# A change to a kernel

A Trainium2 kernel in Tile. Each change is traced through the code before it is run; then its result is given, and at the end why.

## The inputs

From the reference program:

~~~python
kernel_name = 'mk_gnn_preln_d1_gnn_r8_ca77dd'
_drawn_inputs = setup_inputs
def setup_inputs(seed: int=0):
    np.random.seed(seed)
    _w = jnp.asarray
    def _rec_inputs():
        import jax
        import jax.numpy as jnp
        _gk = jax.random.key(seed)
        x = -0.000202 + 1 * jax.random.normal(jax.random.fold_in(_gk, 1), (6250, 128), jnp.float32)
        src = jax.random.randint(jax.random.fold_in(_gk, 2), (200000,), 0, 6250, jnp.int32)
        dst = jnp.minimum((6250 * jax.random.uniform(jax.random.fold_in(_gk, 3), (200000,)) ** 2.0).astype(jnp.int32), 49999)
        _o = jnp.argsort(dst, stable=True)
        src = src[_o]
        dst = dst[_o]
        edge_attr_20 = jax.random.uniform(jax.random.fold_in(_gk, 11), (200000, 20), jnp.float32, 0.0, 1)
        edge_weight1 = jax.random.uniform(jax.random.fold_in(_gk, 13), (200000, 1), jnp.float32, 0.0, 1)
        return (x, src, dst, edge_attr_20, edge_weight1)
    x, src, dst, edge_attr_20, edge_weight1 = _rec_inputs()
    def _L0_gnn_setup():
        import jax, jax.numpy as jnp
        import numpy as np
        N_ATOMS = 6250
        N_PAIRS = 200000
        F = 128
        NF = 128
        RBF = 20
        LOG2 = float(np.log(2.0))
        def shifted_softplus(x):
            return jax.nn.softplus(x) - LOG2
        key = jax.random.key(seed)
        ks = jax.random.split(key, 12)
        inv = lambda n: 1.0 / np.sqrt(n)
        return {'atomic_embedding': jax.random.normal(ks[0], (N_ATOMS, F), jnp.float32), 'pair_indices': jax.random.randint(ks[1], (2, N_PAIRS), 0, N_ATOMS, jnp.int32), 'f_ij': jax.random.uniform(ks[2], (N_PAIRS, RBF), jnp.float32), 'f_ij_cutoff': jax.random.uniform(ks[3], (N_PAIRS, 1), jnp.float32), 'W_in': jax.random.normal(ks[4], (F, NF), jnp.float32) * inv(F), 'W_f1': jax.random.normal(ks[5], (RBF, NF), jnp.float32) * inv(RBF), 'b_f1': jnp.zeros((NF,), jnp.float32), 'W_f2': jax.random.normal(ks[6], (NF, NF), jnp.float32) * inv(NF), 'b_f2': jnp.zeros((NF,), jnp.float32), 'W_o1': jax.random.normal(ks[7], (NF, F), jnp.float32) * inv(NF), 'b_o1': jnp.zeros((F,), jnp.float32), 'W_o2': jax.random.normal(ks[8], (F, F), jnp.float32) * inv(F), 'b_o2': jnp.zeros((F,), jnp.float32)}
    _L0_gnn_all = _L0_gnn_setup()
    _L0_gnn_in = {k: v for k, v in _L0_gnn_all.items() if k in ('W_in', 'W_f1', 'b_f1', 'W_f2', 'b_f2', 'W_o1', 'b_o1', 'W_o2', 'b_o2')}
    del _L0_gnn_all
    return {'x': x, 'src': src, 'dst': dst, 'edge_attr_20': edge_attr_20, 'edge_weight1': edge_weight1, 'L0_gnn_W_in': _L0_gnn_in['W_in'], 'L0_gnn_W_f1': _L0_gnn_in['W_f1'], 'L0_gnn_b_f1': _L0_gnn_in['b_f1'], 'L0_gnn_W_f2': _L0_gnn_in['W_f2'], 'L0_gnn_b_f2': _L0_gnn_in['b_f2'], 'L0_gnn_W_o1': _L0_gnn_in['W_o1'], 'L0_gnn_b_o1': _L0_gnn_in['b_o1'], 'L0_gnn_W_o2': _L0_gnn_in['W_o2'], 'L0_gnn_b_o2': _L0_gnn_in['b_o2']}
def setup_inputs(seed=0):
    import zlib
    import numpy as np
    out = dict(_drawn_inputs(seed))
    spreads = {'L0_gnn_b_f1': (0.0, 0.1),
     'L0_gnn_b_f2': (0.0, 0.1),
     'L0_gnn_b_o1': (0.0, 0.1),
     'L0_gnn_b_o2': (0.0, 0.1)}
    factors = {}
    for name, (base, spread) in spreads.items():
        noise = np.random.default_rng([zlib.crc32(name.encode()), seed]).standard_normal(out[name].shape)
        drawn = base * np.exp(spread * noise) if base else spread * noise
        out[name] = jnp.asarray(drawn.astype(out[name].dtype))
    for name, factor in factors.items():
        out[name] = (out[name] * factor).astype(out[name].dtype)
    return out
~~~

## The kernel

This version passes the check below.

~~~python
from contextlib import ExitStack
import concourse.bass as bass
import concourse.tile as tile
from concourse import mybir
from concourse._compat import with_exitstack
F32 = mybir.dt.float32
BF16 = mybir.dt.bfloat16
I32 = mybir.dt.int32
I16 = mybir.dt.int16
F16 = mybir.dt.float16
AF = mybir.ActivationFunctionType
ALU = mybir.AluOpType
AX = mybir.AxisListType
PSUM = bass.MemoryType.PSUM
DRAM = bass.MemoryType.DRAM
SP = mybir.EngineType.SP
EPS = 1e-5
P = 128
SC = 1024
SEG = 512
DENSE_RATE = 2.2
PREP_GAP = 18
WIN = 42
NR = 3 * WIN
NACC = 4
EARLY_N = 256
@with_exitstack
def tile_gnn(ctx: ExitStack, tc: tile.TileContext, x, fB, cT, srcT, srcr, dstr, win_, wf1, wf2, bias, bo1c, wo1,
             wo2, consts, ident, out, n_edges):
    nc = tc.nc
    N = out.shape[0]
    NP = x.shape[0]
    NB, RB, BE = fB.shape
    EP = NB * BE
    KF = 6 * RB
    K1 = KF + 3
    FE = RB * BE // P
    NSC = EP // SC
    HALF = NSC // 2
    NCH = -(-n_edges // P)
    NQ = -(-NCH // 4)
    NPT = NP // P
    groups = node_groups(NP)
    tgroups = [(g * 512, min(4, (NP - g * 512) // P)) for g in range(-(-NP // 512))]
    NG = len(groups)
    caps = base_caps(NP, NSC)
    ACC_R = NP + P
    ZR = 10 if ACC_R % 10 == 0 else 1
    K1_END, K2_END, K3_END = 0, 8, 64
    Z2, Z3 = (0, 0, 1, 1, 1), (4, 6, 8, 10, 11)
    CE = min(128, EP // P)
    spread = big(NSC)
    rounds, dense_units = dense_plan(NQ, NCH, NP, NG) if spread else ([], {})
    dense_slot = {q: (k, j) for k, qs in enumerate(rounds) for j, q in enumerate(qs)}
    order = {}
    for q in range(NQ):
        if q not in dense_slot:
            for c in range(min(4, NCH - 4 * q)):
                order[4 * q + c] = len(order)
    RET = max(120, len(order) - 48)
    cp = ctx.enter_context(tc.tile_pool(name="cp", bufs=1))
    dp = ctx.enter_context(tc.tile_pool(name="dp", bufs=1, space=DRAM))
    ld = ctx.enter_context(tc.tile_pool(name="ld", bufs=3))
    wk = ctx.enter_context(tc.tile_pool(name="wk", bufs=2))
    sp_ = ctx.enter_context(tc.tile_pool(name="sp", bufs=4))
    ps = ctx.enter_context(tc.tile_pool(name="ps", bufs=2, space=PSUM))
    accs = []
    for k in range(NACC):
        a_ = dp.tile([ACC_R, P], F32, name=f"acc{k}")
        accs.append(a_)
    tab = dp.tile([NP * 3, P], BF16, name="tab")
    reld = dp.tile([NSC, SC], BF16, name="reld")
    src16 = dp.tile([NSC, SC], I16, name="src16")
    fsd = dp.tile([NB, 6, RB * BE], BF16, name="fsd")
    con = cp.tile([P, 16], F32, name="con")
    loads = {}
    st = {}
    fst = {}
    idt = cp.tile([P, P], F32, name="idt")
    x_sb = cp.tile([P, NPT, P], F32, name="x_sb")
    win_sb = cp.tile([P, P], F32, name="win_sb")
    w1f = cp.tile([K1, P], F32, name="w1f")
    w2 = cp.tile([P, P], F32, name="w2")
    bf = cp.tile([3, P], F32, name="bf")
    bo2b = cp.tile([P, P], F32, name="bo2b")
    bo1_sb = cp.tile([P, 1], F32, name="bo1_sb")
    srcT_sb = cp.tile([P, EP // P], I32, name="srcT_sb")
    cT_sb = cp.tile([P, EP // P], F32, name="cT_sb")
    wo1_sb = cp.tile([P, P], F32, name="wo1_sb")
    wo2_sb = cp.tile([P, P], F32, name="wo2_sb")
    accT = cp.tile([P, NP], F32, name="accT")
    zero = accT[:, :ACC_R // ZR] if ZR > 1 else cp.tile([P, ACC_R], F32, name="zero")
    iot = cp.tile([P, 512], F16, name="iot")
    rowid = con[:, 0:1]
    wgt = con[:, 1:2]
    wgt2 = con[:, 2:3]
    trash = con[:, 3:4]
    half = con[:, 4:5]
    def zero_piece(eng, k, j, parts=1):
        v = accs[k].rearrange("(p t) f -> p (t f)", p=P).rearrange("p (r e) -> r p e", r=ZR)
        w = ACC_R // ZR // parts
        for h in range(parts):
            eng.dma_start(v[j][:, h * w:(h + 1) * w], zero[:, :w])
    def xt_load(g):
        o, T = groups[g]
        nc.sync.dma_start(x_sb[:, o // P:o // P + T], x[o:o + T * P, :].rearrange("(t p) f -> p t f", p=P))
    pst = {}
    def prep_stat(g):
        o, T = groups[g]
        bn = wk.tile([P, 4, 6], F32, tag="bn", name="bn", bufs=1)
        mv = wk.tile([P, 4, 2], F32, tag="mv", name="mv", bufs=1)
        for t in range(T):
            nc.vector.bn_stats(bn[:, t], x_sb[:, o // P + t])
        for t in range(T):
            nc.vector.bn_aggr(mv[:, t], bn[:, t])
        var = wk.tile([P, 4], F32, tag="var", name="var", bufs=1)
        nc.vector.tensor_scalar(var[:, :T], mv[:, :T, 1], EPS, None, op0=ALU.add)
        pst[g] = {"mv": mv, "var": var}
    def prep_rs0(g):
        T = groups[g][1]
        r0 = wk.tile([P, 4], F32, tag="r0", name="r0", bufs=1)
        nc.scalar.activation(r0[:, :T], pst[g]["var"][:, :T], AF.Ln)
        nc.scalar.activation(r0[:, :T], r0[:, :T], AF.Exp, scale=-0.5)
        pst[g]["r0"] = r0
    def prep_norm(g):
        o, T = groups[g]
        rs = wk.tile([P, 4], F32, tag="rs", name="rs", bufs=1)
        r0 = pst[g]["r0"]
        nc.vector.tensor_tensor(rs[:, :T], r0[:, :T], r0[:, :T], op=ALU.mult)
        nc.vector.tensor_tensor(rs[:, :T], rs[:, :T], pst[g]["var"][:, :T], op=ALU.mult)
        nc.vector.tensor_scalar(rs[:, :T], rs[:, :T], -0.5, 1.5, op0=ALU.mult, op1=ALU.add)
        nc.vector.tensor_tensor(rs[:, :T], rs[:, :T], r0[:, :T], op=ALU.mult)
        xn = wk.tile([P, 4, P], F32, tag="rm", name="xn", bufs=1)
        for t in range(T):
            nc.vector.tensor_scalar(xn[:, t], x_sb[:, o // P + t], pst[g]["mv"][:, t, 0:1], rs[:, t:t + 1],
                                    op0=ALU.subtract, op1=ALU.mult)
        pst[g]["xn"] = xn
    def prep_tp(g):
        T = groups[g][1]
        hps = ps.tile([P, 4, P], F32, tag="W", name="hps")
        for t in range(T):
            nc.tensor.transpose(hps[:, t, :], pst[g]["xn"][:, t, :], idt)
        pst[g]["hps"] = hps
    def prep_relu(g):
        T = groups[g][1]
        h = wk.tile([P, 4, P], F32, tag="h", name="h", bufs=1)
        nc.scalar.activation(h[:, :T], pst[g]["hps"][:, :T], AF.Relu)
        pst[g]["h"] = h
    def prep_mm(g):
        T = groups[g][1]
        xps = ps.tile([P, 4, P], F32, tag="W", name="xps")
        for t in range(T):
            nc.tensor.matmul(xps[:, t, :], pst[g]["h"][:, t, :], win_sb, start=True, stop=True)
        pst[g]["xs"] = xps
    def prep_x1(g):
        T = groups[g][1]
        x3 = wk.tile([P, 4, 3, P], BF16, tag="x3", name="x3", bufs=1)
        nc.scalar.copy(x3[:, :T, 0], pst[g]["xs"][:, :T])
        pst[g]["x3"] = x3
    def prep_rm(g):
        T = groups[g][1]
        rm = wk.tile([P, 4, P], F32, tag="rm", name="rm", bufs=1)
        nc.vector.tensor_tensor(rm[:, :T], pst[g]["xs"][:, :T], pst[g]["x3"][:, :T, 0], op=ALU.subtract)
        pst[g]["rm"] = rm
    def prep_x2(g):
        T = groups[g][1]
        nc.scalar.copy(pst[g]["x3"][:, :T, 1], pst[g]["rm"][:, :T])
    def prep_x3(g):
        o, T = groups[g]
        w = T * P
        x3 = pst[g]["x3"]
        nc.vector.tensor_tensor(x3[:, :T, 2], pst[g]["rm"][:, :T], x3[:, :T, 1], op=ALU.subtract)
        tab_write(g)
    def tab_write(g):
        o, T = groups[g]
        nc.sync.dma_start(tab[o * 3:(o + T * P) * 3, :].rearrange("(t p k) f -> p t k f", t=T, k=3),
                          pst[g]["x3"][:, :T])
        del pst[g]
    def fb_load(b):
        t_ = ld.tile([P, FE], F32, tag="fb", name="fb", bufs=2)
        nc.sync.dma_start(t_, fB[b].rearrange("r e -> (r e)").rearrange("(p e) -> p e", p=P))
        fst[b] = {"f": t_}
    def fb_1(b):
        f3 = wk.tile([P, 3, FE], BF16, tag="f3", name="f3", bufs=2)
        nc.scalar.copy(f3[:, 0], fst[b]["f"])
        fst[b]["f3"] = f3
    def fb_2(b):
        fr = wk.tile([P, FE], F32, tag="fr", name="fr", bufs=1)
        nc.vector.tensor_tensor(fr, fst[b]["f"], fst[b]["f3"][:, 0], op=ALU.subtract)
        fst[b]["fr"] = fr
    def fb_3(b):
        nc.scalar.copy(fst[b]["f3"][:, 1], fst[b]["fr"])
    def fb_4(b):
        f3 = fst[b]["f3"]
        nc.vector.tensor_tensor(f3[:, 2], fst[b]["fr"], f3[:, 1], op=ALU.subtract)
        v = fsd[b].rearrange("g (p e) -> p g e", p=P)
        nc.sync.dma_start(v[:, 0:3], f3[:, 0:1].to_broadcast([P, 3, FE]))
        nc.sync.dma_start(v[:, 3:5], f3[:, 1:2].to_broadcast([P, 2, FE]))
        nc.sync.dma_start(v[:, 5:6], f3[:, 2:3])
        del fst[b]
    def load_sc(s):
        n = min(SC, NQ * SEG - s * SC)
        pp, hh, nh = s % HALF, s // HALF, n // SEG
        top = caps[s]
        ft = fts[s % len(fts)]
        b, o = s * SC // BE, s * SC % BE
        nc.sync.dma_start(ft[:KF, :n], fsd[b].rearrange("g (r e) -> (g r) e", r=RB)[:, o:o + n])
        sb = ld.tile([P, SC], I16, tag="sb", name="sb")
        nc.sync.dma_start(sb[:, :n], src16[s:s + 1, :n].to_broadcast([P, n]))
        rb = ld.tile([NR, SC], BF16, tag="rb", name="rb")
        nc.sync.dma_start(rb[:, :n], reld[s:s + 1, :n].to_broadcast([NR, n]))
        wn = ld.tile([NR, 2, P], BF16, tag="wn", name="wn")
        _, regs = nc.values_load_multi_w_load_instructions(
            base_i[pp:pp + 1, hh, 0:nh], engines=[SP], min_val=0, max_val=top,
            skip_runtime_bounds_check_because="clamped on the chip to [0, top]")
        for j in range(nh):
            nc.sync.dma_start(wn[:, j, :], tab[bass.ds(regs[j] * 3, NR), :])
        loads[s] = (ft, sb, rb, wn)
    def s1_pe(q):
        ft = loads[q // 2][0]
        j = q % 2
        z = ps.tile([P, 512], F32, tag="z", name="z")
        nc.tensor.matmul(z, ws, ft[:K1, j * SEG:(j + 1) * SEG], start=True, stop=True)
        st[q] = {"z": z}
    def s1_exp(q):
        e = wk.tile([P, 512], F32, tag="e", name="e")
        nc.scalar.activation(e, st[q]["z"], AF.Abs)
        nc.scalar.activation(e, e, AF.Exp, scale=-1.0)
        st[q]["e"] = e
    def s1_ln(q):
        l = wk.tile([P, 512], F32, tag="l", name="l")
        nc.scalar.activation(l, st[q]["e"], AF.Ln, bias=half, scale=0.5)
        st[q]["l"] = l
    def s1_oh(q):
        rb = loads[q // 2][2]
        j = q % 2
        oh = wk.tile([NR, 512], BF16, tag="oh", name="oh")
        nc.vector.tensor_scalar(oh, rb[:, j * SEG:(j + 1) * SEG], rowid[:NR], None, op0=ALU.is_equal)
        st[q]["oh"] = oh
    def s1_eq(q):
        if q in dense_slot:
            return
        sb = loads[q // 2][1]
        j = q % 2
        eq = wk.tile([P, 4, P], F32, tag="eq", name="eq", bufs=3)
        nc.vector.tensor_tensor(eq, sb[:, j * SEG:(j + 1) * SEG].rearrange("p (c i) -> p c i", c=4),
                                srcT_sb[:, q * 4:q * 4 + 4].unsqueeze(2).to_broadcast([P, 4, P]), op=ALU.is_equal)
        st[q]["eq"] = eq
    def s1_guard(q):
        a = wk.tile([P, 512], F32, tag="a", name="a")
        nc.vector.scalar_tensor_tensor(a, st[q]["z"], 0.0, st[q]["l"], op0=ALU.max, op1=ALU.add)
        st[q]["a"] = a
    def nchunks(q):
        return min(4, NCH - 4 * q)
    def s2_pe_x(q):
        wn = loads[q // 2][3]
        j = q % 2
        xg = ps.tile([P, 4, P], F32, tag="xg", name="xg", bufs=1)
        for c in range(4):
            nc.tensor.matmul(xg[:, c, :], st[q]["oh"][:, c * P:(c + 1) * P], wn[:, j, :], start=True, stop=True)
        st[q]["xg"] = xg
    def s2_pe_w(q):
        W = ps.tile([P, 4, P], F32, tag="W", name="W")
        nc.tensor.matmul(W.rearrange("p c f -> p (c f)"), ones3[:, :P], b2rep.rearrange("k c f -> k (c f)"),
                         start=True, stop=False)
        for c in range(4):
            nc.tensor.matmul(W[:, c, :], st[q]["a"][:, c * P:(c + 1) * P], w2, start=False, stop=(c == 3))
        st[q]["W"] = W
    def s2_copy(q):
        xc = wk.tile([P, 4, P], F32, tag="xc", name="xc")
        for c in range(4):
            nc.scalar.mul(xc[:, c, :], st[q]["xg"][:, c, :], cT_sb[:, 4 * q + c:4 * q + c + 1])
        st[q]["xc"] = xc
    def s2_m(q):
        m = ms[q % 3]
        nc.vector.tensor_tensor(m[:, :, :P], st[q]["W"], st[q]["xc"], op=ALU.mult)
        st[q]["m"] = m
    def s3_pe(q):
        if q in dense_slot:
            return
        m = st[q]["m"]
        st[q]["p"] = []
        for h in range(2):
            pp = ps.tile([P, 2, 256], F32, tag="P", name="pp")
            for c in range(2):
                k = 2 * h + c
                nc.tensor.matmul(pp[:, c, :129], st[q]["eq"][:, k, :], m[:, k, :129], start=True, stop=True)
            st[q]["p"].append(pp)
    def s3_copy(q, h):
        if q in dense_slot:
            if h == 0:
                s4_part(q, 0)
            return
        if h == 0:
            st[q]["s"] = sp_.tile([P, 4, 132], F32, tag="s", name="s")
        nc.scalar.copy(st[q]["s"][:, 2 * h:2 * h + 2, :129], st[q]["p"][h][:, :, :129])
    def s3_idx(q):
        if q in dense_slot:
            s4_rem(q, 1)
            return
        s = st[q]["s"]
        jf = sp_.tile([P, 4], F32, tag="jf", name="jf")
        if late.get("jg") != q // 8:
            late["jg"] = q // 8
            late["jd"] = sp_.tile([P, 32], F32, tag="jd", name="jd", bufs=2)
            q8 = q // 8 * 32
            n8 = min(32, EP // P - q8)
            nc.vector.tensor_scalar(late["jd"][:, :n8], srcT_sb[:, q8:q8 + n8], trash, None, op0=ALU.subtract)
        jd = late["jd"][:, 4 * (q % 8):4 * (q % 8) + 4]
        ji = sp_.tile([P, 4], I32, tag="ji", name="ji")
        nc.vector.scalar_tensor_tensor(jf, s[:, :, 128], wgt2, jd, op0=ALU.is_lt, op1=ALU.mult)
        nc.vector.tensor_scalar(ji, jf, trash, None, op0=ALU.add)
        st[q]["ji"] = ji
    def acc_of(k):
        if k < K1_END:
            return 0
        if k < K2_END:
            return k % 2
        if k < K3_END:
            return k % 3
        if k < RET:
            return k % 4
        return 1 + k % 3
    def s4_part(q, k):
        r_, j = dense_slot[q]
        if j == 0 and k == 0:
            parts[r_] = wk.tile([P, 8, 3, P], BF16, tag="parts", name="parts")
            sfs[r_] = wk.tile([P, 8], F32, tag="sf", name="sf")
        src_ = st[q]["m"][:, :, :P] if k == 0 else st[q]["rem"]
        nc.scalar.copy(parts[r_][:, 4 * j:4 * j + 4, k], src_)
    def s4_rem(q, k):
        r_, j = dense_slot[q]
        pt = parts[r_][:, 4 * j:4 * j + 4]
        if k == 1:
            rem = wk.tile([P, 4, P], F32, tag="rem", name="rem", bufs=1)
            nc.vector.tensor_tensor(rem, st[q]["m"][:, :, :P], pt[:, :, 0], op=ALU.subtract)
            nc.vector.tensor_copy(sfs[r_][:, 4 * j:4 * j + 4], srcT_sb[:, 4 * q:4 * q + 4])
            st[q]["rem"] = rem
        else:
            nc.vector.tensor_tensor(pt[:, :, 2], st[q]["rem"], pt[:, :, 1], op=ALU.subtract)
            del st[q]
    def unit_oh(u):
        r_, b, d = u
        w = min(512, NP - b * 512)
        oh = wk.tile([P, 512], BF16, tag="doh", name="doh", bufs=6)
        nc.vector.tensor_scalar(oh[:, :w], iot[:, :w], float(512 * b), sfs[r_][:, d:d + 1], op0=ALU.add,
                                op1=ALU.is_equal)
        dst_[u] = oh
    def unit_mm(u):
        r_, b, d = u
        w = min(512, NP - b * 512)
        if d == 0:
            dst_["dn"] = ps.tile([P, 512], F32, tag="dn", name="dn", bufs=1)
        oh = dst_.pop(u)
        for k in range(3):
            nc.tensor.matmul(dst_["dn"][:, :w], parts[r_][:, d, k], oh[:, :w], start=(d == 0 and k == 0),
                             stop=(d == 7 and k == 2))
    def unit_evac(r_, b):
        w = min(512, NP - b * 512)
        v = accT[:, b * 512:b * 512 + w]
        nc.vector.tensor_tensor(v, dst_.pop("dn")[:, :w], v, op=ALU.add)
    parts, sfs, dst_ = {}, {}, {}
    def s3_scatter(q):
        if q in dense_slot:
            return
        for c in range(nchunks(q)):
            nc.gpsimd.indirect_dma_start(
                out=accs[acc_of(order[4 * q + c])][:, :],
                out_offset=bass.IndirectOffsetOnAxis(ap=st[q]["ji"][:, c:c + 1], axis=0), in_=st[q]["s"][:, c, :P],
                in_offset=None, compute_op=ALU.add)
        del st[q]
    idx = {}
    late = {}
    def load_idx(s):
        dst_sb = wk.tile([HALF, SC], I32, tag="parts", name="dst_sb")
        nc.sync.dma_start(dst_sb, dstr[s * HALF:(s + 1) * HALF])
        src_i = wk.tile([HALF, SC], I32, tag="parts", name="src_i")
        nc.sync.dma_start(src_i, srcr[s * HALF:(s + 1) * HALF])
        idx[s] = (dst_sb, src_i)
    def src_cast(s):
        s16 = wk.tile([HALF, SC], I16, tag="s16", name="s16", bufs=1)
        nc.vector.tensor_copy(s16, idx[s][1])
        nc.sync.dma_start(src16[s * HALF:(s + 1) * HALF, :], s16)
    with tc.manual_schedule():
        nc.scalar.preload_act_table_set("natural_log_exp_and_others")
        nc.gpsimd.memset(zero, 0.0)
        fb_load(0)
        xt_load(0)
        nc.scalar.dma_start(con, consts)
        nc.sync.dma_start(idt, ident)
        load_idx(0)
        nc.sync.dma_start(win_sb, win_)
        nc.sync.dma_start(w1f, wf1)
        nc.sync.dma_start(srcT_sb[:, :CE], srcT[:, :CE])
        nc.sync.dma_start(w2, wf2)
        nc.sync.dma_start(bf, bias[0:1, :].to_broadcast([3, P]))
        nc.sync.dma_start(cT_sb[:, :CE], cT[:, :CE])
        for j in range(ZR):
            zero_piece(nc.gpsimd, 0, j)
        for j in range(ZR):
            zero_piece(nc.gpsimd, 1, j, 2)
        base_i = cp.tile([HALF, 2, 2], I32, name="base_i")
        ext = cp.tile([HALF, 4], F32, name="ext")
        onesc = cp.tile([P, 1], F32, name="onesc")
        ones3 = cp.tile([3, 512], BF16, name="ones3")
        nc.vector.memset(onesc, 1.0)
        fts = []
        for i in range(3):
            ft_ = cp.tile([P, SC], BF16, name=f"ft{i}")
            fts.append(ft_)
        def split3(dst, src, rows, c0, tag):
            p = cp.tile([rows, 3, P], BF16, name=f"{tag}_parts")
            r = cp.tile([rows, P], F32, name=f"{tag}_rem")
            nc.vector.tensor_copy(p[:, 0], src)
            nc.vector.tensor_tensor(r, src, p[:, 0], op=ALU.subtract)
            nc.vector.tensor_copy(p[:, 1], r)
            nc.vector.tensor_tensor(p[:, 2], r, p[:, 1], op=ALU.subtract)
            nc.vector.tensor_scalar(dst, p[:, 0], con[:rows, c0:c0 + 1], None, op0=ALU.mult)
            for k in range(1, 3):
                nc.vector.scalar_tensor_tensor(dst, p[:, k], con[:rows, c0 + k:c0 + k + 1], dst, op0=ALU.mult,
                                               op1=ALU.add)
        def rel(s):
            dst_sb = idx[s][0]
            nc.vector.tensor_scalar(base_i[:, s, :], dst_sb[:, ::SEG], con[:HALF, 5 + s:6 + s], 0.0, op0=ALU.min,
                                    op1=ALU.max)
            rel_f = wk.tile([HALF, SC], F32, tag="rel_f", name="rel_f", bufs=1)
            nc.vector.tensor_tensor(
                rel_f.rearrange("p (h e) -> p h e", h=2), dst_sb.rearrange("p (h e) -> p h e", h=2),
                base_i[:, s, :].unsqueeze(2).to_broadcast([HALF, 2, SEG]), op=ALU.subtract)
            rel_b = wk.tile([HALF, SC], BF16, tag="rel_b", name="rel_b", bufs=1)
            nc.vector.tensor_scalar(rel_b, rel_f, 255.0, None, op0=ALU.min)
            nc.sync.dma_start(reld[s * HALF:(s + 1) * HALF, :], rel_b)
            return rel_f
        def rel_ext(s, rel_f):
            nc.vector.tensor_reduce(ext[:, s:s + 1], rel_f, axis=AX.X, op=ALU.max)
            nc.vector.tensor_reduce(ext[:, 2 + s:3 + s], rel_f, axis=AX.X, op=ALU.min)
        if NB > 1:
            fb_load(1)
        fb_1(0)
        prep_stat(0)
        prep_rs0(0)
        fb_2(0)
        prep_norm(0)
        prep_tp(0)
        fb_3(0)
        prep_relu(0)
        prep_mm(0)
        fb_4(0)
        rel0 = rel(0)
        prep_x1(0)
        src_cast(0)
        prep_rm(0)
        prep_x2(0)
        ws = cp.tile([K1, P], BF16, name="ws")
        split3(ws, w1f, K1, 7, "w1")
        prep_x3(0)
        nc.vector.memset(fts[0][96:P, :], 1.0)
        load_sc(0)
        nc.vector.memset(ones3, 1.0)
        b2p = cp.tile([3, P], BF16, name="b2p")
        split3(b2p, bf, 3, 10, "b2")
        b2rep = cp.tile([3, 4, P], BF16, name="b2rep")
        nc.vector.tensor_copy(b2rep, b2p.unsqueeze(1).to_broadcast([3, 4, P]))
        ms = []
        for i in range(3):
            m_ = cp.tile([P, 4, 132], F32, name=f"m{i}")
            nc.vector.tensor_copy(m_[:, :, 128:129], wgt.unsqueeze(1).to_broadcast([P, 4, 1]))
            ms.append(m_)
        nc.vector.memset(fts[1][96:P, :], 1.0)
        nc.vector.memset(fts[2][96:P, :], 1.0)
        if NQ > 2:
            load_sc(1)
        hooks = {}
        def at(i, point, fn, *a):
            hooks.setdefault((i, point), []).append((fn, a))
        def run(i, point):
            for fn, a in hooks.pop((i, point), []):
                fn(*a)
        def late_cols():
            nc.sync.dma_start(srcT_sb[:, CE:], srcT[:, CE:])
            nc.sync.dma_start(cT_sb[:, CE:], cT[:, CE:])
        if spread:
            at(3, "D2", rel_ext, 0, rel0)
        else:
            rel_ext(0, rel0)
        if CE < EP // P:
            at(20, "L", late_cols)
        def second_half():
            r = rel(1)
            src_cast(1)
            rel_ext(1, r)
        if spread:
            at(12, "L", load_idx, 1)
            at(14, "D2", second_half)
        else:
            load_idx(1)
            second_half()
        for j in range(ZR):
            at(Z2[j // 2] if spread else 0, "L", zero_piece, nc.sync, 2, j)
        for j in range(ZR):
            at(Z3[j // 2] if spread else 0, "L", zero_piece, nc.sync, 3, j)
        for g in range(1, NG):
            if not spread:
                xt_load(g)
                for fn in (prep_stat, prep_rs0, prep_norm, prep_tp, prep_relu, prep_mm, prep_x1, prep_rm, prep_x2,
                           prep_x3):
                    fn(g)
                continue
            t0 = prep_start(g)
            at(t0 - 3, "L", xt_load, g)
            at(t0 - 1, "D2", prep_stat, g)
            at(t0, "A1", prep_rs0, g)
            at(t0, "D2", prep_norm, g)
            at(t0 + 1, "PE2", prep_tp, g)
            at(t0 + 2, "A1", prep_relu, g)
            at(t0 + 2, "PE2", prep_mm, g)
            at(t0 + 3, "A1", prep_x1, g)
            at(t0 + 3, "D1", prep_rm, g)
            at(t0 + 3, "A2", prep_x2, g)
            at(t0 + 3, "D2", prep_x3, g)
        for b in range(1, NB):
            t0 = max(1, 8 * b - 12)
            if b > 1:
                at(max(0, t0 - 3), "L", fb_load, b)
            at(t0, "A1", fb_1, b)
            at(t0, "D2", fb_2, b)
            at(t0 + 1, "A1", fb_3, b)
            at(t0 + 1, "D2", fb_4, b)
        mid = NQ // 2 if spread else 0
        nc.vector.memset(accT[:, ACC_R // ZR:] if ZR > 1 else accT, 0.0)
        nc.gpsimd.iota(iot, pattern=[[1, 512]], base=0, channel_multiplier=0, allow_small_or_imprecise_dtypes=True)
        def late_loads():
            nc.sync.dma_start(bo2b, bias[1:2, :].to_broadcast([P, P]))
            nc.sync.dma_start(bo1_sb, bo1c)
            nc.sync.dma_start(wo1_sb, wo1)
            nc.sync.dma_start(wo2_sb, wo2)
        def r0_load(g):
            o, T = tgroups[g]
            t_ = ld.tile([P, 4, P], F32, tag="f3", name="r0t", bufs=2)
            nc.sync.dma_start(t_[:, :T], accs[0][o:o + T * P, :].rearrange("(t p) f -> p t f", p=P))
            pst["r", g] = t_
        def r0_tp(g):
            T = tgroups[g][1]
            tp = ps.tile([P, 4, P], F32, tag="dn", name="rtp", bufs=1)
            for t in range(T):
                nc.tensor.transpose(tp[:, t, :], pst["r", g][:, t, :], idt)
            pst["p", g] = tp
        def r0_add(g):
            o, T = tgroups[g]
            v = accT[:, o:o + T * P]
            nc.vector.tensor_tensor(v, pst["p", g].rearrange("p t f -> p (t f)")[:, :T * P], v, op=ALU.add)
        def x_bias(t):
            n = min(4, NPT - t)
            v = x_sb[:, t:t + n]
            nc.vector.tensor_tensor(v, v, bo2b.unsqueeze(1).to_broadcast([P, n, P]),
                                    op=ALU.add)
        at(mid, "L", late_loads)
        for t in range(0, NPT, 4):
            i = mid + 8 * (t // 4) if spread else 0
            at(min(i + 4, NQ + 1), "D2", x_bias, t)
        for g in range(len(tgroups)):
            i = NQ - (len(order) - RET) // 4 + 3 + g // 2 if spread else NQ + 2
            at(min(i, NQ + 2), "L", r0_load, g)
            at(min(i + 2, NQ + 3), "PE2", r0_tp, g)
            at(min(i + 3, NQ + 4), "D1", r0_add, g)
        for q in dense_slot:
            at(q + 3, "A1", s4_part, q, 1)
            at(q + 3, "D1", s4_rem, q, 2)
        for i, us in dense_units.items():
            for u in us:
                at(i - 1, "D1", unit_oh, u)
                at(i, "PE2", unit_mm, u)
                if u[2] == 7:
                    at(i + 1, "D0", unit_evac, u[0], u[1])
        for i in range(NQ + 5):
            if i % 2 == 0 and i // 2 + 2 <= (NQ - 1) // 2:
                load_sc(i // 2 + 2)
            run(i, "L")
            run(i, "D0")
            if i < NQ:
                s1_pe(i)
                s1_exp(i)
                s1_ln(i)
                s1_oh(i)
                s1_eq(i)
            run(i, "A1")
            run(i, "D1")
            if 0 <= i - 1 < NQ:
                s2_pe_x(i - 1)
                s2_pe_w(i - 1)
                s2_copy(i - 1)
            if i < NQ:
                s1_guard(i)
            if 0 <= i - 1 < NQ:
                s2_m(i - 1)
            if 0 <= i - 2 < NQ:
                s3_pe(i - 2)
                s3_copy(i - 2, 0)
                s3_copy(i - 2, 1)
            run(i, "PE2")
            run(i, "A2")
            if 0 <= i - 2 < NQ:
                s3_idx(i - 2)
            run(i, "D2")
            if 0 <= i - 2 < NQ:
                s3_scatter(i - 2)
        assert not hooks, hooks.keys()
    flagf = cp.tile([HALF, 4], F32, name="flagf")
    nc.vector.tensor_scalar(flagf[:, 0:2], ext[:, 0:2], float(WIN), None, op0=ALU.is_ge)
    nc.vector.tensor_scalar(flagf[:, 2:4], ext[:, 2:4], 0.0, None, op0=ALU.is_lt)
    fps = ps.tile([1, 4], F32, tag="xg", name="fps", bufs=1)
    nc.tensor.matmul(fps, onesc[:HALF], flagf, start=True, stop=True)
    flag1 = cp.tile([1, 1], F32, name="flag1")
    nc.vector.tensor_reduce(flag1, fps, axis=AX.X, op=ALU.max)
    flagi = cp.tile([1, 1], I32, name="flagi")
    nc.vector.tensor_scalar(flagi, flag1, 0.0, float(NCH), op0=ALU.is_gt, op1=ALU.mult)
    trips = nc.values_load(flagi, min_val=0, max_val=NCH, skip_runtime_bounds_check_because="0 or the number of chunks")
    with tc.For_i(0, trips, 1) as ci:
        dcol = wk.tile([P, 1], I32, bufs=1, tag="dcol", name="dcol")
        nc.sync.dma_start(dcol, dstr.rearrange("s (e o) -> (s e) o", o=1)[bass.ds(ci * P, P), :])
        rcol = wk.tile([P, 1], BF16, bufs=1, tag="rcol", name="rcol")
        nc.sync.dma_start(rcol, reld.rearrange("s (e o) -> (s e) o", o=1)[bass.ds(ci * P, P), :])
        scol = wk.tile([P, 1], I32, bufs=1, tag="scol", name="scol")
        nc.sync.dma_start(scol, srcr.rearrange("s (e o) -> (s e) o", o=1)[bass.ds(ci * P, P), :])
        ccol = wk.tile([P, 1], F32, bufs=1, tag="ccol", name="ccol")
        nc.sync.dma_start(ccol, cT[:, bass.ds(ci, 1)])
        sb = wk.tile([P, P], I32, bufs=1, tag="fsb", name="fsb")
        nc.sync.dma_start(sb, srcr.rearrange("s e -> (s e)")[bass.ds(ci * P, P)].unsqueeze(0).to_broadcast([P, P]))
        ft = wk.tile([P, P], BF16, bufs=1, tag="fft", name="fft")
        nc.vector.memset(ft[96:P, :], 1.0)
        fsel = fsd.rearrange("b g (r e) -> b (g r) e", r=RB)
        nc.sync.dma_start(ft[:KF, :], fsel[bass.ds(ci // (BE // P), 1), :, bass.ds((ci % (BE // P)) * P, P)]
                          .rearrange("o m e -> (o m) e"))
        x3 = wk.tile([P, 3, P], BF16, bufs=1, tag="fx3", name="fx3")
        nc.gpsimd.indirect_dma_start(out=x3.rearrange("p k f -> p (k f)"), out_offset=None,
                                     in_=tab.rearrange("(n k) f -> n (k f)", k=3),
                                     in_offset=bass.IndirectOffsetOnAxis(ap=dcol[:, 0:1], axis=0))
        ok = wk.tile([P, 4], F32, bufs=1, tag="ok", name="ok")
        nc.vector.tensor_scalar(ok[:, 0:1], rcol, float(WIN), None, op0=ALU.is_ge)
        nc.vector.tensor_scalar(ok[:, 1:2], rcol, 0.0, None, op0=ALU.is_lt)
        nc.vector.tensor_tensor(ok[:, 2:3], ok[:, 0:1], ok[:, 1:2], op=ALU.add)
        nc.vector.tensor_tensor(ok[:, 3:4], ok[:, 2:3], ccol, op=ALU.mult)
        xw = wk.tile([P, P], F32, bufs=1, tag="fxw", name="fxw")
        nc.vector.tensor_tensor(xw, x3[:, 0], x3[:, 1], op=ALU.add)
        nc.vector.tensor_tensor(xw, xw, x3[:, 2], op=ALU.add)
        z = ps.tile([P, P], F32, tag="z", name="fz")
        nc.tensor.matmul(z, ws, ft[:K1, :], start=True, stop=True)
        e = wk.tile([P, P], F32, bufs=1, tag="fe", name="fe")
        nc.scalar.activation(e, z, AF.Abs)
        nc.scalar.activation(e, e, AF.Exp, scale=-1.0)
        nc.scalar.activation(e, e, AF.Ln, bias=half, scale=0.5)
        a = wk.tile([P, P], F32, bufs=1, tag="fa", name="fa")
        nc.vector.scalar_tensor_tensor(a, z, 0.0, e, op0=ALU.max, op1=ALU.add)
        W = ps.tile([P, P], F32, tag="W", name="fW")
        nc.tensor.matmul(W, ones3[:, :P], b2rep[:, 0, :], start=True, stop=False)
        nc.tensor.matmul(W, a, w2, start=False, stop=True)
        m = wk.tile([P, 132], F32, bufs=1, tag="fm", name="fm")
        nc.vector.tensor_copy(m[:, 128:129], wgt)
        nc.vector.scalar_tensor_tensor(m[:, :P], W, ok[:, 3:4], xw, op0=ALU.mult, op1=ALU.mult)
        eq = wk.tile([P, P], F32, bufs=1, tag="feq", name="feq")
        nc.vector.tensor_tensor(eq, sb, scol.to_broadcast([P, P]), op=ALU.is_equal)
        pp = ps.tile([P, 132], F32, tag="P", name="fpp")
        nc.tensor.matmul(pp[:, :129], eq, m[:, :129], start=True, stop=True)
        s = wk.tile([P, P], F32, bufs=1, tag="fs", name="fs")
        nc.scalar.copy(s, pp[:, :P])
        dlt = wk.tile([P, 2], F32, bufs=1, tag="dlt", name="dlt")
        nc.vector.tensor_scalar(dlt[:, 0:1], scol, trash, None, op0=ALU.subtract)
        nc.vector.scalar_tensor_tensor(dlt[:, 1:2], pp[:, 128:129], wgt2, dlt[:, 0:1], op0=ALU.is_lt, op1=ALU.mult)
        ji = wk.tile([P, 1], I32, bufs=1, tag="fji", name="fji")
        nc.vector.tensor_scalar(ji, dlt[:, 1:2], trash, None, op0=ALU.add)
        nc.gpsimd.indirect_dma_start(out=accs[1][:, :], out_offset=bass.IndirectOffsetOnAxis(ap=ji[:, 0:1], axis=0),
                                     in_=s, in_offset=None, compute_op=ALU.add)
    with tc.manual_schedule():
        tl = {}
        def t_load(g):
            o, T = tgroups[g]
            al = []
            for k in range(1, NACC):
                t_ = ld.tile([P, 4, P], F32, tag=("sb", "rb", "fb")[k - 1], name=f"a{k}", bufs=(3, 3, 2)[k - 1])
                nc.sync.dma_start(t_[:, :T], accs[k][o:o + T * P, :].rearrange("(t p) f -> p t f", p=P))
                al.append(t_)
            tl[g] = {"a": al}
        def t_sum1(g):
            o, T = tgroups[g]
            a1, a2, a3 = tl[g]["a"]
            nc.gpsimd.tensor_tensor(a2[:, :T], a2[:, :T], a3[:, :T], op=ALU.add)
        def t_sum2(g):
            T = tgroups[g][1]
            a1, a2, _ = tl[g]["a"]
            nc.vector.tensor_tensor(a1[:, :T], a1[:, :T], a2[:, :T], op=ALU.add)
        def t_tp(g):
            T = tgroups[g][1]
            tp = ps.tile([P, 4, P], F32, tag="P", name="tp")
            for t in range(T):
                nc.tensor.transpose(tp[:, t, :], tl[g]["a"][0][:, t, :], idt)
            tl[g]["tp"] = tp
        def t_cp(g):
            w = tgroups[g][1] * P
            o = tgroups[g][0]
            oT = wk.tile([P, 512], F32, tag="xc", name="oT")
            nc.vector.tensor_tensor(oT[:, :w], tl[g]["tp"].rearrange("p t f -> p (t f)")[:, :w], accT[:, o:o + w],
                                    op=ALU.add)
            tl[g]["oT"] = oT
        def t_z(g):
            w = tgroups[g][1] * P
            z = ps.tile([P, 512], F32, tag="z", name="tz")
            nc.tensor.matmul(z[:, :w], wo1_sb, tl[g]["oT"][:, :w], start=True, stop=True)
            e = wk.tile([P, 512], F32, tag="e", name="te")
            nc.scalar.activation(e[:, :w], z[:, :w], AF.Abs, bias=bo1_sb)
            r = wk.tile([P, 512], F32, tag="eq", name="tr", bufs=3)
            nc.scalar.activation(r[:, :w], z[:, :w], AF.Relu, bias=bo1_sb)
            tl[g].update(r=r, e=e)
        def t_ln(g):
            w = tgroups[g][1] * P
            e = tl[g]["e"]
            nc.scalar.activation(e[:, :w], e[:, :w], AF.Exp, scale=-1.0)
            l = wk.tile([P, 512], F32, tag="l", name="tl")
            nc.scalar.activation(l[:, :w], e[:, :w], AF.Ln, bias=half, scale=0.5)
            tl[g]["l"] = l
        def t_act(g):
            w = tgroups[g][1] * P
            a = wk.tile([P, 512], F32, tag="a", name="ta")
            nc.vector.tensor_tensor(a[:, :w], tl[g]["r"][:, :w], tl[g]["l"][:, :w], op=ALU.add)
            tl[g]["act"] = a
        def t_y(g):
            W = ps.tile([P, 4, P], F32, tag="W", name="tW")
            for t in range(tgroups[g][1]):
                nc.tensor.matmul(W[:, t, :], tl[g]["act"][:, t * P:(t + 1) * P], wo2_sb, start=True, stop=True)
            tl[g]["W"] = W
        def t_out(g):
            o, T = tgroups[g]
            w = T * P
            y = wk.tile([P, 4, P], F32, tag="parts", name="y")
            nc.vector.tensor_tensor(y[:, :T], tl[g]["W"][:, :T], x_sb[:, o // P:o // P + T, :], op=ALU.add)
            full = min(T, max(0, (N - o) // P))
            if full:
                nc.sync.dma_start(out[o:o + full * P, :].rearrange("(t p) f -> p t f", p=P), y[:, :full])
            rest = min(N - o, w) - full * P
            if rest > 0:
                nc.sync.dma_start(out[o + full * P:o + full * P + rest, :], y[:rest, full, :])
        TG = len(tgroups)
        for j in range(-3, TG + 4):
            if 0 <= j + 3 < TG:
                t_load(j + 3)
            if 0 <= j + 1 < TG:
                t_sum1(j + 1)
            if 0 <= j < TG:
                t_sum2(j)
            if 0 <= j - 3 < TG:
                t_act(j - 3)
            if 0 <= j - 2 < TG:
                t_z(j - 2)
            if 0 <= j - 1 < TG:
                t_tp(j - 1)
                t_cp(j - 1)
            if 0 <= j - 2 < TG:
                t_ln(j - 2)
            if 0 <= j - 3 < TG:
                t_y(j - 3)
            if 0 <= j - 4 < TG:
                t_out(j - 4)
def dense_plan(nq, nch, n, ng):
    nb = -(-n // 512)
    rounds, units, qs = [], {}, [20, 36]
    credit, i, end = 0.0, 42, nq - 20
    q0 = 0
    while True:
        seq = [(len(rounds), (b + 2) % nb, d) for b in range(nb) for d in range(8)]
        k, plan = 0, {}
        while k < len(seq) and i < end:
            credit = min(3.0, credit + DENSE_RATE)
            while credit >= 1.0 and k < len(seq):
                plan.setdefault(i, []).append(seq[k])
                credit -= 1.0
                k += 1
                if seq[k - 1][2] == 7:
                    break
            i += 1
        if k < len(seq):
            return rounds, units
        for j, us in plan.items():
            units.setdefault(j, []).extend(us)
        start = min(plan)
        rounds.append(qs)
        qs = [start + 8, start + 24]
        if qs[-1] + 6 > i or max(qs) >= nq - 2:
            return rounds, units
def node_groups(n):
    first = min(EARLY_N, n)
    return [(0, first // P)] + [(o, min(4, (n - o) // P)) for o in range(first, n, 512)]
def big(n_sc):
    return n_sc >= 64
def prep_start(g):
    return 6 + PREP_GAP * (g - 1)
def base_caps(n, n_sc):
    groups = node_groups(n)
    caps = []
    for s in range(n_sc):
        ready = n
        if big(n_sc) or s < 2:
            for g in range(1, len(groups)):
                if prep_start(g) + 3 >= 2 * s - 4:
                    ready = groups[g][0]
                    break
        caps.append(ready - WIN)
    return caps
def _layout(inputs):
    import numpy as np
    p = "L0_gnn_"
    x = np.asarray(inputs["x"])
    src, dst = np.asarray(inputs["src"]), np.asarray(inputs["dst"])
    f, c = np.asarray(inputs["edge_attr_20"]), np.asarray(inputs["edge_weight1"])
    n, e = x.shape[0], src.shape[0]
    rb = f.shape[1]
    be = 4 * SC
    np_ = -(-n // P) * P
    ep = -(-e // be) * be
    pad = ep - e
    xp = np.pad(x, ((0, np_ - n), (0, 0)))
    fp = np.pad(f, ((0, pad), (0, 0)))
    srcp = np.pad(src, (0, pad))
    dstp = np.pad(dst, (0, pad), mode="edge")
    n_sc = ep // SC
    caps = np.array(base_caps(np_, n_sc), np.float32)
    lane = np.arange(P)
    con = np.zeros((P, 16), np.float32)
    con[:, 0] = lane // 3
    con[:, 1] = np.power(3.0, 63.0 - lane)
    con[:, 2] = 2.0 * con[:, 1]
    con[:, 3] = np_ + lane
    con[:, 4] = 0.5
    con[:n_sc // 2, 5] = caps[:n_sc // 2]
    con[:n_sc // 2, 6] = caps[n_sc // 2:]
    part = np.array([0, 1, 2, 0, 1, 0])
    for r in range(6 * rb + 3):
        con[r, 7 + (part[r // rb] if r < 6 * rb else r - 6 * rb)] = 1.0
    for r in range(3):
        con[r, 10 + r] = 1.0
    idt = np.eye(P).astype(np.float32)
    wf1, bf1 = np.asarray(inputs[p + "W_f1"]), np.asarray(inputs[p + "b_f1"])
    return {
        "x": xp,
        "fB": fp.reshape(-1, be, rb).transpose(0, 2, 1),
        "cT": np.pad(c[:, 0], (0, pad)).reshape(-1, P).T,
        "srcT": srcp.reshape(-1, P).T,
        "srcr": srcp.reshape(-1, SC),
        "dstr": dstp.reshape(-1, SC),
        "win": np.asarray(inputs[p + "W_in"]),
        "wf1": np.concatenate([wf1] * 6 + [bf1[None]] * 3, 0),
        "wf2": np.asarray(inputs[p + "W_f2"]),
        "bias": np.stack([np.asarray(inputs[p + "b_f2"]), np.asarray(inputs[p + "b_o2"])]),
        "bo1": np.asarray(inputs[p + "b_o1"]).reshape(-1, 1),
        "wo1": np.asarray(inputs[p + "W_o1"]),
        "wo2": np.asarray(inputs[p + "W_o2"]),
        "consts": con,
        "ident": idt,
    }
def kernel(**inputs):
    import numpy as np
    import concourse.bacc as bacc
    from concourse.bass_utils import run_bass_kernel_spmd
    n_nodes, n_edges = inputs["x"].shape[0], inputs["src"].shape[0]
    nc = bacc.Bacc("TRN2", target_bir_lowering=False, num_devices=1)
    arrays, args = {}, []
    for name, a in _layout(inputs).items():
        a = np.ascontiguousarray(a)
        arrays[f"in_{name}_dram"] = a
        args.append(nc.dram_tensor(f"in_{name}_dram", a.shape, mybir.dt.from_np(a.dtype), kind="ExternalInput").ap())
    args.append(nc.dram_tensor("out_0_dram", (n_nodes, P), F32, kind="ExternalOutput").ap())
    with tile.TileContext(nc) as tc:
        tile_gnn(tc, *args, n_edges)
    r = run_bass_kernel_spmd(nc, [arrays], core_ids=[0])
    return r.results[0]["out_0_dram"]
~~~

## The check

Each version is built for the chip and then run in the instruction-level simulator with its race detector on. The run must end, and the outputs must be finite and agree with the reference within bounds. A version can fail by a data race, a semaphore race, a deadlock, NaN or inf, wrong values, a read of memory that it has not written, or a refusal by the build. The simulator fills memory that was never written with NaN and refuses most reads of bytes that still belong to an earlier tile. Tile gives a tile its slot at its first write; tiles of one tag take their slots in the order in which the code first writes them, while other ready work may be reordered; a deadlock over slots is found when the kernel is built.

## Change 1, to the kernel above

~~~diff
--- before.py
+++ after.py
@@ -18,7 +18,9 @@
 P = 128
 SC = 1024
 SEG = 512
-DENSE_RATE = 2.2
+SLOW = (2, 2, 2, 2)
+FAST = (3, 3, 2)
+FIRST = ([1, 3], [5, 7])
 PREP_GAP = 18
 WIN = 42
 NR = 3 * WIN
@@ -50,7 +52,7 @@
     Z2, Z3 = (0, 0, 1, 1, 1), (4, 6, 8, 10, 11)
     CE = min(128, EP // P)
     spread = big(NSC)
-    rounds, dense_units = dense_plan(NQ, NCH, NP, NG) if spread else ([], {})
+    rounds, dense_units = dense_plan(NQ, NP, prep_start(NG)) if spread else ([], {})
     dense_slot = {q: (k, j) for k, qs in enumerate(rounds) for j, q in enumerate(qs)}
     order = {}
     for q in range(NQ):
@@ -372,9 +374,9 @@
     idx = {}
     late = {}
     def load_idx(s):
-        dst_sb = wk.tile([HALF, SC], I32, tag="parts", name="dst_sb")
+        dst_sb = wk.tile([HALF, SC], I32, tag="idx", name="dst_sb", bufs=2)
         nc.sync.dma_start(dst_sb, dstr[s * HALF:(s + 1) * HALF])
-        src_i = wk.tile([HALF, SC], I32, tag="parts", name="src_i")
+        src_i = wk.tile([HALF, SC], I32, tag="idx", name="src_i", bufs=2)
         nc.sync.dma_start(src_i, srcr[s * HALF:(s + 1) * HALF])
         idx[s] = (dst_sb, src_i)
     def src_cast(s):
@@ -730,7 +732,7 @@
         def t_out(g):
             o, T = tgroups[g]
             w = T * P
-            y = wk.tile([P, 4, P], F32, tag="parts", name="y")
+            y = wk.tile([P, 4, P], F32, tag="idx", name="y", bufs=2)
             nc.vector.tensor_tensor(y[:, :T], tl[g]["W"][:, :T], x_sb[:, o // P:o // P + T, :], op=ALU.add)
             full = min(T, max(0, (N - o) // P))
             if full:
@@ -759,32 +761,26 @@
                 t_y(j - 3)
             if 0 <= j - 4 < TG:
                 t_out(j - 4)
-def dense_plan(nq, nch, n, ng):
+def dense_plan(nq, n, busy):
     nb = -(-n // 512)
-    rounds, units, qs = [], {}, [20, 36]
-    credit, i, end = 0.0, 42, nq - 20
-    q0 = 0
+    rounds, units = [], {}
+    i = 8
     while True:
-        seq = [(len(rounds), (b + 2) % nb, d) for b in range(nb) for d in range(8)]
-        k, plan = 0, {}
-        while k < len(seq) and i < end:
-            credit = min(3.0, credit + DENSE_RATE)
-            while credit >= 1.0 and k < len(seq):
-                plan.setdefault(i, []).append(seq[k])
-                credit -= 1.0
-                k += 1
-                if seq[k - 1][2] == 7:
-                    break
-            i += 1
-        if k < len(seq):
+        r, start, plan = len(rounds), i, []
+        for b in range(nb):
+            pat = SLOW if i < busy else FAST
+            d = 0
+            for k in pat:
+                plan += [(i, (r, (b + 2) % nb, d + j)) for j in range(k)]
+                d += k
+                i += 1
+        qs = FIRST[r] if r < 2 else [prev + 8, prev + 24]
+        prev = start
+        if i > nq - 16:
             return rounds, units
-        for j, us in plan.items():
-            units.setdefault(j, []).extend(us)
-        start = min(plan)
+        for j, u in plan:
+            units.setdefault(j, []).append(u)
         rounds.append(qs)
-        qs = [start + 8, start + 24]
-        if qs[-1] + 6 > i or max(qs) >= nq - 2:
-            return rounds, units
 def node_groups(n):
     first = min(EARLY_N, n)
     return [(0, first // P)] + [(o, min(4, (n - o) // P)) for o in range(first, n, 512)]
~~~

### Trace

1. The diff, in order.
   - Constants: `DENSE_RATE` goes; `SLOW`, `FAST` and `FIRST` come.
   - Call: `dense_plan(NQ, NP, prep_start(NG))`.
   - `load_idx`: two tiles leave tag `parts` for a new tag `idx` with two slots.
   - `t_out`: `y` also moves to `idx`.
   - `dense_plan`: new unit times and new dense segments. This moves uses of `parts`, `sf`, `rem`, `doh`, PSUM tag `dn`, `accT`, and the numbering in `order`.

2. Sizes. NP = 6272, EP = 49 * 4096 = 200704, NSC = 196, NCH = 1563, NQ = 391, NG = 13, nb = 13, and busy = 6 + 18*12 = 222. `SLOW` sums to 8 over four steps and `FAST` to 8 over three, so every block gets d = 0..7 once.

3. Plan by hand, as (qs; unit steps).
   - r0: [1,3]; 8..59.
   - r1: [5,7]; 60..111.
   - r2: [68,84]; 112..163.
   - r3: [120,136]; 164..215.
   - r4: [172,188]; blocks at 216 and 220 are slow, then eleven fast ones, 216..256.
   - r5: [224,240]; 257..295.
   - r6: [265,281]; 296..334.
   - r7: [304,320]; 335..373, with i = 374, not above 375.
   - r8 ends at 413 and is dropped before its append.

   `prev` is first read at r = 2, after being set. No q repeats. The last evacuation hook is at 374, within `range(NQ + 5)`, so `assert not hooks` holds on this count.

4. Are the split parts complete before their units? For q, part 0 is written at step q+2 by `s3_copy`, `rem` and `sfs` at q+2 by `s3_idx`, and parts 1 and 2 at q+3. Round 0 is whole at step 6 and its first `unit_oh` is at 7. Round 1 is whole at 10 against 59. Round 2 is whole at 87 against 111, and round 7 at 323 against 334. Every name exists before its first read.

5. Can a two-slot `parts` or `sf` tile be requested while its previous holder still has later readers in program order? That could close a cycle under the manual order. Round 2 allocates at step 70, and round 0's last matmul is at 59. Round 3: 122 against 111. Round 4: 174 against 163. Round 5: 226 against 215. Round 6: 267 against 256. Round 7: 306 against 295. Each old tile is finished in program order. Rounds 0 and 1 take the two slots at 3 and 7 and hold them past `load_idx(1)` at step 12, which is possible since the index tiles no longer share the tag.

6. `rem` has one slot. q = 1 writes it at step 3 and last reads it at step 4, point D1; q = 3 writes at 5, q = 5 at 7, q = 7 at 9. The spacing of two steps leaves a gap. `ms[q % 3]` for q = 1 is read at step 3 and rewritten by `s2_m(4)` at step 5, after those readers.

7. `doh` has six slots. In a fast stretch, step i at D1 creates up to three tiles for i+1 while the three for i wait for PE2 of i. Is a seventh needed? The tiles for i-1 were consumed at PE2 of i-1, earlier in PE order. Six is exact and suffices.

8. `dn` has one slot. Block 2 of round 0 runs at steps 8..11 with `start` only at d == 0, k == 0. Its evacuation is at step 12 point D0, before the next block's d = 0 at step 12 PE2. A fast block such as 257..259 is evacuated at 260 D0. The last matmul is at 373 and evacuation at 374. With 16 dense q, `len(order)` = 1563 - 64 = 1499, RET = 1451, and `r0_tp` starts at 391 - 12 + 3 + 2 = 384, so the `dn` users do not interleave. The last chunk that may use acc0, k = 1450, lies in q = 378, scattered at step 380; `r0_load` is first at 382. Nothing later writes acc0 there, since `acc_of` gives 1..3 and the fallback uses acc1.

9. `zero` is `accT[:, :640]`, because ACC_R = 6400 and ZR = 10. Do early units dirty it before the zeroing DMAs? `zero_piece` for acc3 is issued up to step 11. The block order (b + 2) % 13 puts block 2, columns 1024..1535, first at step 12. Block 0 is b = 11, steps 52..55, evacuated at 56. Tile orders that write after the DMA reads, and the DMAs precede it in the program anyway. Columns 640 and up are memset before the loop, as is `iot`, so the first add reads initialised bytes.

10. Does leaving out q = 1, 3, 5, 7 change the scatter targets unsafely? k = 8 now falls in q = 4, scattered at step 6, and acc2's pieces are issued at 0 and 1. k = 64 arrives near q = 20, after acc3's last piece at 11. `late["jd"]` for group 0 is made at q = 0 and reused by 2, 4 and 6. Dense q read `srcT_sb` columns 4q..4q+3. Columns below 128 are loaded at the start, and the rest at step 20, before q = 68 needs them.

11. `idx` tag. `load_idx(0)` fills both slots and `rel(0)` and `src_cast(0)` read them before the loop. `rel_ext(0)` reads only `rel_f`. `load_idx(1)` at step 12 takes both again and `second_half` at 14 reads them. The tail's `y` comes much later, and its output DMA guards reuse. Shapes are 4096 bytes and 2048 bytes, inside the slot.

12. Space per partition. Tag `parts` stays 2 * 6144 bytes, since the BF16 tile was already the largest, so growth is 8192. Pool `cp` is about 85.7 KB, mostly `x_sb` 25088, `accT` 25088, `srcT_sb` and `cT_sb` 12544, and `ms` and `fts` 12480. `ld` is 23040, `wk` about 84000 with `idx`, and `sp` 8960. The sum is about 201.7 KB against about 212,800 bytes of usable space, which the Trainium skill's page "SBUF — State Buffer" gives as about 208 KiB. The margin is about 11 KB. PSUM tags are unchanged: z 2, W 2, xg 1, P 2, dn 1, eight banks.

13. Could early units deadlock against the preparation of nodes? Group 1 has `prep_tp` at 7, `prep_mm` at 8 and `prep_rm` at D1 of 9. The preparation hooks are registered before the unit hooks, and the matmuls that `unit_oh` waits for are of an earlier step. `s4_part(q, 1)` on ScalarE waits for a VectorE write of the previous step. All edges point backwards in program order.

14. Numerics. Sixteen segments take the three-part BF16 path, accumulated in FP32, and are excluded from the scatter by `q in dense_slot`. Each is counted once: 13 blocks cover 0..6271, the last with w = 128. The riskiest access is the `accT` evacuation beside the `zero` alias. It closes by the rotation `(b + 2) % nb` and the write-after-read tracking in step 9. The forecast is a pass.

Verdict before the run: it passes the check (chance of passing: 91 in 100).

### Result

The version passed the check.

## Why change 1 passed

A near version deadlocked:

~~~text
DeadlockException: Deadlock detected!
Tile dst_sb_1008 (needed by I-1009, InstDMACopy from kernel.py::378) is waiting for a slot of tag 'parts' of pool 'wk' (bufs=2); all of that tag's slots are held by parts_440, parts_690.
If the tiles on a line above must be live at the same time, raise bufs= for their tag or give some of them another tag.
  line 866, in kernel: with tile.TileContext(nc) as tc:
~~~

From that version to this one:

~~~diff
--- before.py
+++ after.py
@@ -375,7 +375,7 @@
     late = {}
     def load_idx(s):
-        dst_sb = wk.tile([HALF, SC], I32, tag="parts", name="dst_sb")
+        dst_sb = wk.tile([HALF, SC], I32, tag="idx", name="dst_sb", bufs=2)
         nc.sync.dma_start(dst_sb, dstr[s * HALF:(s + 1) * HALF])
-        src_i = wk.tile([HALF, SC], I32, tag="parts", name="src_i")
+        src_i = wk.tile([HALF, SC], I32, tag="idx", name="src_i", bufs=2)
         nc.sync.dma_start(src_i, srcr[s * HALF:(s + 1) * HALF])
         idx[s] = (dst_sb, src_i)
@@ -733,5 +733,5 @@
             o, T = tgroups[g]
             w = T * P
-            y = wk.tile([P, 4, P], F32, tag="parts", name="y")
+            y = wk.tile([P, 4, P], F32, tag="idx", name="y", bufs=2)
             nc.vector.tensor_tensor(y[:, :T], tl[g]["W"][:, :T], x_sb[:, o // P:o // P + T, :], op=ALU.add)
             full = min(T, max(0, (N - o) // P))
~~~

The easiest place to break was the `parts` tag with its two slots. The new plan puts `FIRST = ([1, 3], [5, 7])` before the loop step that runs `at(12, "L", load_idx, 1)`. Round 0 takes one `parts` tile at step 3, and its last matmul is at step 59. Round 1 takes the other at step 7 and needs it until step 111.

In the near version `dst_sb` still had `tag="parts"`. Its DMA at step 12 therefore waited for a slot that step 59 frees at the earliest. The message says so: `dst_sb_1008` waits, and `parts_440` and `parts_690`, which by the plan are likely the tiles of rounds 0 and 1, hold both slots. Under the manual order the segment loads of `load_sc`, also on `nc.sync`, stand behind that DMA, and the work up to step 59 needs them, so the wait likely closes into the cycle there.

Here `tag="idx", name="dst_sb", bufs=2` gives the index tiles their own two slots. The first pair is read by `rel(0)` and `src_cast(0)` before the loop, so both are free at step 12. The rule comes from the message: tiles that must be live together need more `bufs` or another tag. Later rounds reuse `parts` in time: round 2 at step 70 after 59, round 7 at 306 after 295.

The trace in hindsight. The forecast was right. Step 5 decided it, with step 11: round 0 and 1 hold both `parts` slots from steps 3 and 7, "possible since the index tiles no longer share the tag", and the `idx` pair is free before step 12.

Step 8 is false in "The last chunk that may use acc0, k = 1450": `k % 4` gives 2 there, so it uses acc2; the last acc0 chunk is k = 1448. Chunk 1448 + 64 = 1512 is also in q = 378, so scatter step 380 before load step 382 stands. Step 9 says that `iot` is memset; `nc.gpsimd.iota` writes it, also before the loop, so its reads are still of initialised bytes.

The plan's ranges and the space sum of about 201.7 KB recount correctly. The run settles the doubts about slots, space and `dn` for the checker; chip behaviour is not run.

To carry over. When a schedule change moves the first use of a tile tag earlier or lengthens its lifetime, list every other tile under that tag, late hooks included, and compare each allocation step with the last reader of the slot it needs.
